# A change to a kernel

A Trainium2 kernel in Tile for eight cores. Each change is traced through the code before it is run; then its result is given, and at the end why.

## The inputs

From the reference program:

~~~python
kernel_name = 'mk_seq_postln_d1_jaxref_r4_0fdc2e'
_drawn_inputs = setup_float32
def setup_float32(seed: int=0):
    np.random.seed(seed)
    _w = jnp.asarray
    def _L0_attn_setup():
        import jax, jax.numpy as jnp
        import numpy as np
        LN_EPS = 1e-05
        def _phi(x):
            return jax.nn.elu(x) + 1.0
        key = jax.random.key(0)
        ks = jax.random.split(key, 5)
        B, N, D = (4, 2048, 256)
        s = 1.0 / np.sqrt(D)
        return {'H': jax.random.normal(ks[0], (B, N, D), dtype=jnp.float32), 'W_qkv': jax.random.normal(ks[1], (3 * D, D), dtype=jnp.float32) * s, 'b_qkv': jax.random.normal(ks[2], (3 * D,), dtype=jnp.float32) * 0.01, 'W_proj': jax.random.normal(ks[3], (D, D), dtype=jnp.float32) * s, 'b_proj': jax.random.normal(ks[4], (D,), dtype=jnp.float32) * 0.01, 'gamma': jnp.ones((D,), dtype=jnp.float32), 'beta': jnp.zeros((D,), dtype=jnp.float32)}
    _L0_attn_in = _L0_attn_setup()
    def _L0_ffn_setup():
        import jax, jax.numpy as jnp
        import numpy as np
        B, S, H = (4, 512, 256)
        E = 8
        GS = 2
        NG = E // GS
        F = int(H * 4 * (2.0 / 3.0))
        key = jax.random.key(0)
        ks = jax.random.split(key, 7)
        sc_h = 1.0 / np.sqrt(H)
        sc_f = 1.0 / np.sqrt(F)
        return {'x': jax.random.normal(ks[0], (B, S, H), dtype=jnp.float32), 'Wr': jax.random.normal(ks[1], (H, E), dtype=jnp.float32) * sc_h, 'br': jnp.zeros((E,), dtype=jnp.float32), 'W_up': jax.random.normal(ks[2], (NG, H, F), dtype=jnp.float32) * sc_h, 'b_up': jax.random.normal(ks[3], (NG, F), dtype=jnp.float32) * 0.01, 'W_down': jax.random.normal(ks[4], (E, F, H), dtype=jnp.float32) * sc_f, 'b_down': jax.random.normal(ks[5], (E, H), dtype=jnp.float32) * 0.01}
    _L0_ffn_in = _L0_ffn_setup()
    _d = {'L0_attn_H': _L0_attn_in['H'], 'L0_attn_W_qkv': _L0_attn_in['W_qkv'], 'L0_attn_b_qkv': _L0_attn_in['b_qkv'], 'L0_attn_W_proj': _L0_attn_in['W_proj'], 'L0_attn_b_proj': _L0_attn_in['b_proj'], 'L0_attn_gamma': _L0_attn_in['gamma'], 'L0_attn_beta': _L0_attn_in['beta'], 'L0_ffn_Wr': _L0_ffn_in['Wr'], 'L0_ffn_br': _L0_ffn_in['br'], 'L0_ffn_W_up': _L0_ffn_in['W_up'], 'L0_ffn_b_up': _L0_ffn_in['b_up'], 'L0_ffn_W_down': _L0_ffn_in['W_down'], 'L0_ffn_b_down': _L0_ffn_in['b_down']}
    _x0 = _d['L0_attn_H']
    _d['L0_attn_H'] = jax.random.normal(jax.random.fold_in(jax.random.key(0), 1), (1, 4096, 256), dtype=_x0.dtype)
    del _x0
    return _d
def setup_float32(seed=0):
    import zlib
    import numpy as np
    out = dict(_drawn_inputs(seed))
    spreads = {'L0_attn_gamma': (1.0, 0.2), 'L0_attn_beta': (0.0, 0.1), 'L0_ffn_br': (0.0, 0.1)}
    factors = {'L0_ffn_b_up': 25.214, 'L0_ffn_b_down': 8.0}
    for name, (base, spread) in spreads.items():
        noise = np.random.default_rng([zlib.crc32(name.encode()), seed]).standard_normal(out[name].shape)
        drawn = base * np.exp(spread * noise) if base else spread * noise
        out[name] = jnp.asarray(drawn.astype(out[name].dtype))
    for name, factor in factors.items():
        out[name] = (out[name] * factor).astype(out[name].dtype)
    return out
def setup_inputs():
    return {k: jnp.asarray(v).astype(jnp.bfloat16) for k, v in setup_float32(0).items()}
~~~

## The kernel

This version passes the check below.

~~~python
import concourse.bass as bass
from concourse import mybir
from concourse.masks import make_identity
F32 = mybir.dt.float32
BF = mybir.dt.bfloat16
ACT = mybir.ActivationFunctionType
ALU = mybir.AluOpType
AX = mybir.AxisListType
GROUPS = [list(range(8))]
LN_EPS = 1e-5
F = 682
REM = 42
M = 15
NR = 6
def input_shard_spec():
    return {"L0_attn_H": (None, ("core_a", "core_b", "hbm"), None)}
def kernel(tc, ins, outs):
    with (
        tc.sbuf_pool(name="cst", bufs=1) as cst,
        tc.sbuf_pool(name="wk", bufs=4) as wk,
        tc.psum_pool(name="pst", bufs=1) as pst,
        tc.psum_pool(name="pss", bufs=2) as pss,
    ):
        with tc.manual_schedule():
            body(tc, ins, outs, cst, wk, pst, pss)
def body(tc, ins, outs, cst, wk, pst, pss):
    nc = tc.nc
    x = ins["L0_attn_H"]
    out = outs[0]
    DV, AC, PE, PL = nc.vector, nc.scalar, nc.tensor, nc.gpsimd
    def C(shape, dt, nm):
        return cst.tile(shape, dt, name=nm)
    cnt = {"tr": 0}
    def mm(shape, dt, i):
        return pst.tile(shape, dt, name=f"mm{i}")
    def tr(shape, dt, i=None):
        if i is None:
            i = cnt["tr"] % 2
            cnt["tr"] += 1
        return pst.tile(shape, dt, name=f"tr{i}")
    def sm(shape, dt):
        return pss.tile(shape, dt, name="sm")
    wqv = ins["L0_attn_W_qkv"].rearrange("(j p) d -> p j d", p=128)
    x_sb = C([128, 4, 256], BF, "x_sb")
    nc.sync.dma_start(out=x_sb[:], in_=x[0].rearrange("(p t) d -> p t d", t=4))
    wkv_sb = C([128, 4, 256], BF, "wkv_sb")
    AC.dma_start(out=wkv_sb[:], in_=wqv[:, 2:6])
    bqz = C([128, 512], BF, "bqz")
    AC.preload_act_table_set("natural_log_exp_and_others")
    xs = C([128, 8, 256], BF, "xs")
    xv = x[0].rearrange("(a r j) d -> a j r d", a=2, r=8)
    for hh in range(4):
        nc.sync.dma_start(out=xs[32 * hh : 32 * hh + 32], in_=xv[hh % 2])
    wp_sb = C([128, 2, 256], BF, "wp_sb")
    nc.sync.dma_start(out=wp_sb[:], in_=ins["L0_attn_W_proj"].rearrange("(j p) d -> p j d", p=128))
    wq_sb = C([128, 2, 256], BF, "wq_sb")
    nc.sync.dma_start(out=wq_sb[:], in_=wqv[:, 0:2])
    bqT = C([128, 2], BF, "bqT")
    nc.sync.dma_start(out=bqT[:], in_=ins["L0_attn_b_qkv"][0:256].rearrange("(j p) -> p j", p=128))
    bpT = C([128, 2], BF, "bpT")
    nc.sync.dma_start(out=bpT[:], in_=ins["L0_attn_b_proj"].rearrange("(j p) -> p j", p=128))
    gam = C([128, 256], BF, "gam")
    nc.sync.dma_start(out=gam[:], in_=ins["L0_attn_gamma"][None, :].to_broadcast([128, 256]))
    bet = C([128, 256], BF, "bet")
    nc.sync.dma_start(out=bet[:], in_=ins["L0_attn_beta"][None, :].to_broadcast([128, 256]))
    wr_sb = C([128, 2, 8], BF, "wr_sb")
    nc.sync.dma_start(out=wr_sb[:], in_=ins["L0_ffn_Wr"].rearrange("(k p) e -> p k e", p=128))
    br_sb = C([1, 8], BF, "br_sb")
    nc.sync.dma_start(out=br_sb[:], in_=ins["L0_ffn_br"][None, :])
    bu4 = C([4, F], BF, "bu4")
    nc.sync.dma_start(out=bu4[:], in_=ins["L0_ffn_b_up"][:, :])
    ones = C([128, 512], BF, "ones")
    DV.memset(ones[:], 1.0)
    DV.memset(bqz[:], 0.0)
    AC.dma_start(out=bqz[0:1, :], in_=ins["L0_attn_b_qkv"][None, 256:768])
    one0 = C([128, 128], BF, "one0")
    DV.memset(one0[:], 0.0)
    DV.memset(one0[0:1, :], 1.0)
    epst = C([128, 1], F32, "epst")
    DV.memset(epst[:], LN_EPS)
    wur = C([128, 2, 2, 128], BF, "wur")
    DV.memset(wur[:], 0.0)
    burb = C([128, 2], BF, "burb")
    DV.memset(burb[:], 0.0)
    wT = C([128, 4, 128], BF, "wT")
    DV.memset(wT[:], 0.0)
    bd_sb = C([128, 256], BF, "bd_sb")
    DV.memset(bd_sb[:], 0.0)
    wdr = []
    for g in range(4):
        w = C([128, 2, 256], BF, f"wdr{g}")
        DV.memset(w[:], 0.0)
        wdr.append(w)
    wu = [C([128, 2, F], BF, f"wu{g}") for g in range(4)]
    wd = [C([128, 5, 2, 256], BF, f"wd{g}") for g in range(4)]
    def load_up(g):
        nc.sync.dma_start(out=wu[g][:], in_=ins["L0_ffn_W_up"][g].rearrange("(k p) f -> p k f", p=128))
        r0 = REM * (g % 3)
        nc.sync.dma_start(out=burb[r0 : r0 + REM, g // 3 : g // 3 + 1],
                          in_=ins["L0_ffn_b_up"][g, 640:682].rearrange("(p o) -> p o", o=1))
    def load_down(g):
        r0 = REM * (g % 3)
        for e in range(2):
            src = ins["L0_ffn_W_down"][2 * g + e]
            nc.sync.dma_start(out=wd[g][:, :, e, :], in_=src[0:640].rearrange("(k p) d -> p k d", p=128))
            nc.sync.dma_start(out=wdr[g][r0 : r0 + REM, e, :], in_=src[640:682])
    ident = C([128, 128], BF, "ident")
    make_identity(nc, ident[:])
    bmask = C([128, 8], F32, "bmask")
    PL.memset(bmask[:], 1.0)
    PL.affine_select(out=bmask[:], in_=bmask[:], compare_op=ALU.is_ge, fill=0.0, base=0,
                     pattern=[[-16, 8]], channel_multiplier=1)
    PL.affine_select(out=bmask[:], in_=bmask[:], compare_op=ALU.is_ge, fill=0.0, base=15,
                     pattern=[[16, 8]], channel_multiplier=-1)
    v_sb = C([128, 4, 16, 17], BF, "v_sb")
    PL.memset(v_sb[:, :, :, 16:17], 1.0)
    cm = C([128, 2, 256], BF, "cm")
    PL.memset(cm[:], -1.0 / 256)
    for j in range(2):
        blk = cm[:, j, 128 * j : 128 * j + 128]
        PL.tensor_tensor(blk, blk, ident[:], ALU.add)
    iot = C([128, M], F32, "iot")
    PL.iota(iot[:], pattern=[[1, M]], base=1, channel_multiplier=0, allow_small_or_imprecise_dtypes=True)
    Ls = [C([128, M], F32, f"L{i}") for i in range(NR)]
    PL.tensor_scalar(Ls[0][:], iot[:], 1.0 / 16, None, ALU.mult)
    lo = C([128, 1], F32, "lo0")
    PL.memset(lo[:], 0.0)
    identf = C([128, 128], F32, "identf")
    PL.tensor_copy(identf[:], ident[:])
    xa = C([128, 8, 256], BF, "xa")
    with tc.collective(replica_groups=GROUPS, shared_outs=[xa[:]], sems=1) as cc:
        (r,) = cc.sems
        inc = cc.remote_dma_broadcast_einops(xa[:], xs[:].rearrange("p s d -> p (s d)"), remote_sem=r,
                                             rearrange="R p (S t) -> S p R t")
        cc.wait_inc(r, inc, acquire=[xa[:]])
    wpp = C([128, 2, 2, 128], BF, "wpp")
    for j in range(2):
        PL.tensor_copy(wpp[:, j].rearrange("p t (c w) -> p t c w", c=4),
                       wp_sb[:, j, :].rearrange("p (c t w) -> p t c w", c=4, t=2))
    nbq = C([128, 2], F32, "nbq")
    PL.tensor_scalar(nbq[:], bqT[:], -1.0, None, ALU.mult)
    bq1 = C([128, 2], F32, "bq1")
    PL.tensor_scalar(bq1[:], bqT[:], 1.0, None, ALU.add)
    bet2 = C([128, 256], BF, "bet2")
    xb = C([128, 4, 256], F32, "xb")
    def xbeta(T):
        for u in range(2):
            sl = slice(64 * u, 64 * u + 64)
            PL.tensor_tensor(xb[sl, T, :], xa[sl, 2 * T + u, :], bet2[sl], ALU.add)
    def rstd(dst, src, n, nm):
        l = C([128, n], F32, nm)
        AC.activation(l[:], src, ACT.Ln, bias=epst[:])
        AC.activation(dst, l[:], ACT.Exp, scale=-0.5)
    def fill(ps, n):
        for _ in range(n):
            PE.matmul(ps, ones[:, 0:128], ones[:], start=True, stop=True)
    pk = [mm([128, 2, 256], F32, i) for i in range(4)]
    fill(pk[0][:].rearrange("p a b -> p (a b)"), 5)
    xT = C([128, 2, 4, 128], BF, "xT")
    wkvT = C([128, 2, 512], BF, "wkvT")
    for k in range(2):
        ps = tr([128, 4, 128], BF)
        for t in range(4):
            PE.transpose(ps[:, t, :], x_sb[:, t, k * 128 : (k + 1) * 128], ident[:])
        (DV.tensor_copy if k == 0 else AC.copy)(
            xT[:, k].rearrange("p t (c j) -> p t c j", c=4), ps[:].rearrange("p t (j c) -> p t c j", c=4))
    for k in range(2):
        ps = sm([128, 512], BF)
        for j in range(4):
            PE.transpose(ps[:, j * 128 : (j + 1) * 128], wkv_sb[:, j, k * 128 : (k + 1) * 128], ident[:])
        (DV.tensor_copy if k == 0 else AC.copy)(wkvT[:, k, :], ps[:])
    k_sb = C([128, 4, 256], BF, "k_sb")
    exs = {}
    def kvproj(t, h):
        ps = pk[2 * h + t // 2][:, t % 2, :]
        PE.matmul(ps, one0[:], bqz[:, 256 * h : 256 * h + 256], start=True, stop=False)
        for k in range(2):
            PE.matmul(ps, xT[:, k, t, :], wkvT[:, k, 256 * h : 256 * h + 256], start=False, stop=(k == 1))
    for t in range(4):
        kvproj(t, 0)
    wqT = C([128, 2, 256], BF, "wqT")
    pq = tr([128, 2, 256], BF)
    for k in range(2):
        for j in range(2):
            PE.transpose(pq[:, k, j * 128 : (j + 1) * 128], wq_sb[:, j, k * 128 : (k + 1) * 128], ident[:])
    AC.copy(wqT[:], pq[:])
    for t in range(4):
        kvproj(t, 1)
    def kmin(t):
        mn = wk.tile([128, 256], F32, name="mn")
        DV.tensor_scalar(mn[:], pk[t // 2][:, t % 2, :], 0.0, None, ALU.min)
        exs[t] = wk.tile([128, 256], F32, name="ex")
        AC.activation(exs[t][:], mn[:], ACT.Exp)
    def vcp(t):
        AC.copy(v_sb[:, t, :, 0:16], pk[2 + t // 2][:, t % 2, :].rearrange("p (h v) -> p h v", v=16))
    def kfin(t):
        DV.scalar_tensor_tensor(k_sb[:, t, :], pk[t // 2][:, t % 2, :], 0.0, exs[t][:], ALU.max, ALU.add)
    kmin(0)
    kmin(1)
    kmin(2)
    kfin(0)
    kmin(3)
    kfin(1)
    kfin(2)
    kfin(3)
    for t in range(4):
        vcp(t)
    AC.mul(bet2[:], bet[:], 0.5)
    pskv = [sm([128, 8, 17], F32) for _ in range(2)]
    def kvmm(t):
        for hf in range(2):
            PE.matmul(pskv[hf][:].rearrange("p h v -> p (h v)"), k_sb[:, t, hf * 128 : hf * 128 + 128],
                      v_sb[:, t, hf * 8 : hf * 8 + 8, :].rearrange("p h v -> p (h v)"),
                      start=(t == 0), stop=(t == 3))
    qT = C([128, 2, 4, 128], BF, "qT")
    pqs = []
    for hf in range(2):
        ps = tr([128, 512], F32)
        for k in range(2):
            PE.matmul(ps[:], wqT[:, k, hf * 128 : hf * 128 + 128], xT[:, k].rearrange("p t j -> p (t j)"),
                      start=(k == 0), stop=(k == 1))
        pqs.append(ps)
    for t in range(4):
        kvmm(t)
    for hf in range(2):
        rq = wk.tile([128, 512], F32, name="mnq")
        AC.activation(rq[:], pqs[hf][:], ACT.Relu, scale=-1.0, bias=nbq[:, hf : hf + 1])
        exs[4 + hf] = wk.tile([128, 512], F32, name="exq")
        AC.activation(exs[4 + hf][:], rq[:], ACT.Exp, scale=-1.0)
    kvp = C([128, 2, 17], F32, "kvp")
    mk = C([128, 2, 8, 17], F32, "mk")
    for hf in range(2):
        DV.tensor_tensor(mk[:, hf], pskv[hf][:], bmask[:].unsqueeze(2).to_broadcast([128, 8, 17]), ALU.mult)
    DV.tensor_reduce(kvp[:], mk[:].rearrange("p a h v -> p a v h"), AX.X, ALU.add)
    kva = C([128, 8, 34], F32, "kva")
    with tc.collective(replica_groups=GROUPS, shared_outs=[kva[:]], sems=1) as cc:
        (r,) = cc.sems
        inc = cc.remote_dma_broadcast_einops(kva[:], kvp[:].rearrange("p a b -> p (a b)"), remote_sem=r,
                                             repeat="R p f -> S p R f")
        cc.wait_inc(r, inc, acquire=[kva[:]])
    for g in range(4):
        PL.memset(wu[g][0:1, 0, 0:1], 0.0)
    for g in range(4):
        load_up(g)
    nc.sync.dma_start(out=bd_sb[0:8], in_=ins["L0_ffn_b_down"][:, :])
    for g in range(4):
        load_down(g)
    for T in range(4):
        xbeta(T)
    for hf in range(2):
        DV.scalar_tensor_tensor(qT[:, hf].rearrange("p t j -> p (t j)"), pqs[hf][:], bq1[:, hf : hf + 1], exs[4 + hf][:],
                                ALU.add, ALU.max)
    wpT = C([128, 2, 2, 256], BF, "wpT")
    psw = mm([128, 2, 256], F32, 0)
    for t2 in range(2):
        for j in range(2):
            PE.matmul(psw[:, t2, :], wpp[:, j, t2, :], cm[:, j, :], start=(j == 0), stop=(j == 1))
    AC.copy(wpT[:, :, 0, :], psw[:])
    for t2 in range(2):
        DV.scalar_tensor_tensor(wpT[:, t2, 1, :], wpT[:, t2, 0, :], 0.5, gam[:], ALU.mult, ALU.mult)
    bpc = C([1, 2, 256], BF, "bpc")
    psb = mm([1, 256], F32, 1)
    for j in range(2):
        PE.matmul(psb[:], bpT[:, j : j + 1], cm[:, j, :], start=(j == 0), stop=(j == 1))
    AC.copy(bpc[:, 0, :], psb[:])
    DV.scalar_tensor_tensor(bpc[:, 1, :], bpc[:, 0, :], 0.5, gam[0:1, :], ALU.mult, ALU.mult)
    psu = mm([128, 5, 4], BF, 2)
    for ft in range(5):
        PE.transpose(psu[:, ft, :], bu4[:, ft * 128 : ft * 128 + 128], ident[0:4, 0:4])
    bup = C([128, 5, 4], F32, "bup")
    AC.copy(bup[:], psu[:])
    pp = [mm([128, 2, 256], F32, i) for i in range(4)]
    fill(pp[3][:].rearrange("p a b -> p (a b)"), 6)
    for T in range(4):
        PE.matmul(pp[T][:].rearrange("p a b -> p (a b)"), ones[0:1, 0:128], bpc[0:1].rearrange("p a b -> p (a b)"),
                  start=True, stop=False)
    kvs = C([128, 34], F32, "kvs")
    DV.tensor_reduce(kvs[:], kva[:].rearrange("p r f -> p f r"), AX.X, ALU.add)
    kvb = C([128, 2, 8, 17], BF, "kvb")
    DV.tensor_tensor(kvb[:], kvs[:].rearrange("p (a v) -> p a v", a=2).unsqueeze(2).to_broadcast([128, 2, 8, 17]),
                     bmask[:].unsqueeze(1).unsqueeze(3).to_broadcast([128, 2, 8, 17]), ALU.mult)
    o_sb = C([128, 16, 4, 16], BF, "o_sb")
    pden = sm([128, 4, 16], F32)
    pnum = []
    for t in range(4):
        for hf in range(2):
            PE.matmul(pden[:, t, hf * 8 : hf * 8 + 8], qT[:, hf, t, :], kvb[:, hf, :, 16], start=True, stop=True)
    for hf in range(2):
        ps = tr([128, 4, 8, 16], F32)
        for t in range(4):
            PE.matmul(ps[:, t], qT[:, hf, t, :], kvb[:, hf, :, 0:16], start=True, stop=True)
        pnum.append(ps)
    dn = C([128, 4, 16], F32, "dn")
    DV.tensor_scalar(dn[:], pden[:], 1e-6, None, ALU.max)
    rc = C([128, 4, 16], F32, "rc")
    DV.reciprocal(rc[:], dn[:])
    oT = C([128, 2, 16, 32], BF, "oT")
    def omul(T):
        hs = 4 * (T % 2)
        DV.tensor_tensor(o_sb[:, 4 * T : 4 * T + 4].rearrange("p h t v -> p t h v"), pnum[T // 2][:, :, hs : hs + 4, :],
                         rc[:, :, 4 * T : 4 * T + 4].unsqueeze(3).to_broadcast([128, 4, 4, 16]), ALU.mult)
    def otr(T):
        DV.transpose(oT[:, :, 4 * T : 4 * T + 4].rearrange("p t h j -> p h t j"),
                     o_sb[:, 4 * T : 4 * T + 4].rearrange("p h (t2 t1) v -> p h t2 (t1 v)", t1=2))
    x1b = C([128, 4, 256], BF, "x1b")
    x1f = C([128, 4, 256], F32, "x1f")
    sc = C([128, 4, 256], F32, "sc")
    ss = C([128, 4], F32, "ss")
    s2 = C([128, 4], F32, "s2")
    sums = C([128, 4], F32, "sums")
    mean = C([128, 4], F32, "mean")
    msq = C([128, 4], F32, "msq")
    bia = C([128, 4], F32, "bia")
    rs1 = C([128, 4], F32, "rs1")
    rs2 = C([128, 4], F32, "rs2")
    lv = C([128, 8], F32, "lv")
    x1T = C([128, 2, 4, 128], BF, "x1T")
    def proj(T):
        for t2 in range(2):
            PE.matmul(pp[T][:].rearrange("p a b -> p (a b)"), oT[:, t2, 4 * T : 4 * T + 4, :].rearrange("p h j -> p (h j)"),
                      wpT[:, t2].rearrange("p a b -> p (a b)"), start=False, stop=(t2 == 1))
        jk = wk.tile([128, 256], F32, name="jk")
        AC.activation(jk[:], pp[T][:, 0, :], ACT.Square, scale=1.0 / 16, accum_out=ss[:, T : T + 1])
    def rs1f(T):
        AC.activation(lv[:, T : T + 1], ss[:, T : T + 1], ACT.Ln, bias=epst[:])
        AC.activation(rs1[:, T : T + 1], lv[:, T : T + 1], ACT.Exp, scale=-0.5)
    def mom(a, b):
        c = slice(a, b)
        DV.tensor_scalar(mean[:, c], sums[:, c], 1.0 / 256, None, ALU.mult)
        DV.tensor_tensor(msq[:, c], mean[:, c], mean[:, c], ALU.mult)
        DV.tensor_scalar(bia[:, c], msq[:, c], -1.0, LN_EPS / 4, ALU.mult, ALU.add)
    def rs2f(T):
        c = slice(T, T + 1)
        AC.activation(lv[:, 4 + T : 5 + T], s2[:, c], ACT.Ln, bias=bia[:, c])
        AC.activation(rs2[:, c], lv[:, 4 + T : 5 + T], ACT.Exp, scale=-0.5)
    def ln2(T):
        DV.tensor_scalar(x1b[:, T, :], sc[:, T, :], mean[:, T : T + 1], rs2[:, T : T + 1], ALU.subtract, ALU.mult)
    def xtr(P):
        ps = tr([128, 2, 2, 128], BF)
        for i in range(2):
            for k in range(2):
                PE.transpose(ps[:, k, i, :], x1b[:, 2 * P + i, k * 128 : k * 128 + 128], ident[:])
        return ps
    psl = sm([128, 4, 8], F32)
    def logits(T):
        PE.matmul(psl[:, T, :], ones[0:1, 0:128], br_sb[:], start=True, stop=False)
        for k in range(2):
            PE.matmul(psl[:, T, :], x1T[:, k, T, :], wr_sb[:, k, :], start=False, stop=(k == 1))
    def ln1d(T):
        c = slice(T, T + 1)
        DV.scalar_tensor_tensor(sc[:, T, :], pp[T][:, 1, :], rs1[:, c], xb[:, T, :], ALU.mult, ALU.add, accum_out=sums[:, c])
    def ln1a(T):
        jk = wk.tile([128, 256], F32, name="jk")
        AC.activation(jk[:], sc[:, T, :], ACT.Square, scale=1.0 / 16, accum_out=s2[:, T : T + 1])
    fl = sm([128, 512], F32)
    omul(0)
    omul(1)
    otr(0)
    otr(1)
    omul(2)
    omul(3)
    otr(2)
    otr(3)
    fill(fl[:], 4)
    proj(0)
    rs1f(0)
    proj(1)
    rs1f(1)
    ln1d(0)
    proj(2)
    rs1f(2)
    ln1a(0)
    ln1d(1)
    proj(3)
    rs1f(3)
    ln1a(1)
    mom(0, 2)
    ln1d(2)
    rs2f(0)
    rs2f(1)
    ln1d(3)
    ln1a(2)
    mom(2, 4)
    ln2(0)
    ln2(1)
    ln1a(3)
    rs2f(2)
    rs2f(3)
    fill(fl[:], 6)
    px = xtr(0)
    AC.copy(x1T[:, :, 0:2], px[:])
    logits(0)
    logits(1)
    ln2(2)
    ln2(3)
    px = xtr(1)
    DV.tensor_copy(x1T[:, :, 2:4], px[:])
    logits(2)
    logits(3)
    for g in range(4):
        PL.tensor_copy(wur[:, :, g // 3, REM * (g % 3) : REM * (g % 3) + REM], wu[g][:, :, 640:682])
    bur = C([128, 2], F32, "bur")
    PL.tensor_copy(bur[:], burb[:])
    for T in range(4):
        PL.tensor_scalar(x1f[:, T, :], sc[:, T, :], mean[:, T : T + 1], rs2[:, T : T + 1], ALU.subtract, ALU.mult)
    mx = C([128, 4], F32, "mx")
    DV.tensor_reduce(mx[:], psl[:], AX.X, ALU.max)
    lg = C([128, 4, 8], F32, "lg")
    DV.tensor_tensor(lg[:], psl[:], mx[:].unsqueeze(2).to_broadcast([128, 4, 8]), ALU.subtract)
    el = C([128, 4, 8], F32, "el")
    AC.activation(el[:], lg[:], ACT.Exp)
    AC.preload_act_table_set("silu_and_others")
    smx = C([128, 4], F32, "smx")
    DV.tensor_reduce(smx[:], el[:], AX.X, ALU.add)
    rcp = C([128, 4], F32, "rcp")
    DV.reciprocal(rcp[:], smx[:])
    S = C([128, 8, 4], F32, "S")
    DV.tensor_tensor(S[:].rearrange("p e t -> p t e"), el[:], rcp[:].unsqueeze(2).to_broadcast([128, 4, 8]), ALU.mult)
    Se = C([128, 8, 4], F32, "Se")
    with tc.collective(replica_groups=GROUPS, shared_outs=[Se[:]], sems=1) as cc:
        (r,) = cc.sems
        inc = cc.remote_dma_broadcast_einops(Se[:], S[:].rearrange("p e t -> p (e t)"), remote_sem=r,
                                             rearrange="R p (S t) -> S p R t")
        cc.wait_inc(r, inc, acquire=[Se[:]])
    Sf = Se[:].rearrange("p r t -> p (r t)")
    thr = Ls[0]
    state = {"lo": lo, "thr": thr}
    def cmp_round(rd):
        cmp = wk.tile([128, M, 32], BF, name="cmp")
        DV.tensor_tensor(cmp[:], Sf.unsqueeze(1).to_broadcast([128, M, 32]),
                         state["thr"][:].unsqueeze(2).to_broadcast([128, M, 32]), ALU.is_ge)
        cnt = wk.tile([128, M], BF, name="cnt")
        with nc.allow_low_precision("counts up to 32 are exact in bf16"):
            DV.tensor_reduce(cnt[:], cmp[:], AX.X, ALU.add)
        state["cnt"] = cnt
        if rd < NR - 1:
            PL.tensor_scalar(Ls[rd + 1][:], iot[:], 16.0 ** -(rd + 2), state["lo"][:], ALU.mult, ALU.add)
    def pe_round(rd):
        psc = sm([128, M], F32)
        PE.matmul(psc[:], ones[:, 0:128], state["cnt"][:], start=True, stop=True)
        d = 16.0 ** -(rd + 1)
        ge = wk.tile([128, M], F32, name="ge")
        n = C([128, 1], F32, f"n{rd}")
        DV.tensor_scalar(ge[:], psc[:], 511.5, 0.0, ALU.is_ge, ALU.add, accum_out=n[:])
        if rd < NR - 1:
            th2 = C([128, M], F32, f"th{rd}")
            DV.scalar_tensor_tensor(th2[:], n[:].to_broadcast([128, M]), d, Ls[rd + 1][:], ALU.mult, ALU.add)
            state["thr"] = th2
        lo2 = C([128, 1], F32, f"lo{rd+1}")
        DV.tensor_scalar(lo2[:], n[:], d, state["lo"][:], ALU.mult, ALU.add)
        state["lo"] = lo2
        if rd < NR - 1:
            cmp_round(rd + 1)
    mid = [C([128, 5, 512], BF, f"mid{g}") for g in range(4)]
    midr = C([128, 2, 512], BF, "midr")
    x1Tf = [x1T[:, k].rearrange("p t j -> p (t j)") for k in range(2)]
    ring = list(range(6))
    def bank(shape):
        i = ring.pop(0)
        return i, (tr(shape, F32, i - 4) if i >= 4 else mm(shape, F32, i))
    def up(lhs, dst, bias):
        i, ps = bank([128, 512])
        for k in range(2):
            PE.matmul(ps[:], lhs[k], x1Tf[k], start=(k == 0), stop=(k == 1))
        AC.activation(dst, ps[:], ACT.Silu, bias=bias)
        ring.append(i)
    ups = []
    for g in range(4):
        for ft in range(5):
            ups.append(([wu[g][:, k, ft * 128 : ft * 128 + 128] for k in range(2)], mid[g][:, ft, :], bup[:, ft, g : g + 1]))
        if g in (0, 3):
            p = g // 3
            ups.append(([wur[:, k, p, :] for k in range(2)], midr[:, p, :], bur[:, p : p + 1]))
    held = {}
    def down(T, g, n0, n1):
        if n0 == 0:
            held[T, g] = bank([128, 2, 256])
        pf = held[T, g][1][:].rearrange("p a b -> p (a b)")
        for ft in range(n0, n1):
            if ft < 5:
                lt, rt = mid[g][:, ft, T * 128 : T * 128 + 128], wd[g][:, ft]
            else:
                lt, rt = midr[:, g // 3, T * 128 : T * 128 + 128], wdr[g][:]
            PE.matmul(pf, lt, rt.rearrange("p a b -> p (a b)"), start=(ft == 0), stop=(ft == 5))
    plan = []
    def addu(a, b):
        for i in range(a, b):
            plan.append(lambda i=i: up(*ups[i]))
    def addd(T, g):
        for n in (0, 2, 4):
            plan.append(lambda n=n: down(T, g, n, n + 2))
    addu(0, 11)
    addd(0, 0)
    addu(11, 13)
    addd(0, 1)
    addu(13, 16)
    addd(0, 2)
    addu(16, 18)
    addd(1, 0)
    addu(18, 22)
    addd(1, 1)
    addd(0, 3)
    place = {7: 0, 10: 1, 14: 2, 18: 3, 22: 4, 26: 5}
    cmp_round(0)
    for i, q in enumerate(plan):
        q()
        if i in place:
            pe_round(place[i])
    ths = C([128, 8], F32, "ths")
    with tc.collective(replica_groups=GROUPS, shared_outs=[ths[:]], sems=1) as cc:
        (r,) = cc.sems
        inc = cc.remote_dma_broadcast_einops(ths[:].unsqueeze(2), state["lo"][:], remote_sem=r, repeat="R p f -> S p R f")
        cc.wait_inc(r, inc, acquire=[ths[:]])
    AC.preload_act_table_set("natural_log_exp_and_others")
    wgt = C([128, 4, 8], F32, "wgt")
    keep = C([128, 8, 4], F32, "keep")
    DV.tensor_tensor(keep[:], S[:], ths[:].unsqueeze(2).to_broadcast([128, 8, 4]), ALU.is_ge)
    DV.tensor_tensor(wgt[:].rearrange("p t e -> p e t"), keep[:], S[:], ALU.mult)
    mvf = C([128, 4, 2], F32, "mvf")
    rsf = C([128, 4], F32, "rsf")
    acc = [[C([128, 256], F32, f"acc{T}{e}") for e in range(2)] for T in range(4)]
    yb = [C([128, 256], F32, f"yb{T}") for T in range(4)]
    x2o = [C([128, 256], BF, f"x2o{T}") for T in range(4)]
    allo = [C([128, 8, 256], BF, f"allo{T}") for T in range(4)]
    ov = out[0].rearrange("(t hh r j) d -> t hh j r d", t=4, hh=4, r=8)
    def comb(T, g, e, src, dst=None):
        dst = acc[T][e] if dst is None else dst
        w = wgt[:, T, 2 * g + e : 2 * g + e + 1]
        ps = held[T, g][1][:, e, :]
        if src is None:
            DV.tensor_scalar(dst[:], ps, w, None, ALU.mult)
        else:
            DV.scalar_tensor_tensor(dst[:], ps, w, src, ALU.mult, ALU.add)
    def combine(T, g):
        comb(T, g, 0, x1f[:, T, :] if g == 0 else acc[T][0][:])
        comb(T, g, 1, (yb[T][:] if T else None) if g == 0 else acc[T][1][:])
        ring.append(held.pop((T, g))[0])
    def bias_down(T):
        ps = sm([128, 256], F32)
        PE.matmul(ps[:], wT[:, T, :], bd_sb[:], start=True, stop=True)
        AC.copy(yb[T][:], ps[:])
    def stats(T):
        st = wk.tile([128, 6], F32, name="stf")
        DV.bn_stats(st[:], acc[T][0][:])
        DV.bn_aggr(mvf[:, T, :], st[:])
        rstd(rsf[:, T : T + 1], mvf[:, T, 1:2], 1, f"lf{T}")
    def finish(T):
        DV.tensor_scalar(x2o[T][:], acc[T][0][:], mvf[:, T, 0:1], rsf[:, T : T + 1], ALU.subtract, ALU.mult)
        with tc.collective(replica_groups=GROUPS, shared_outs=[allo[T][:]], sems=1) as cc:
            (r,) = cc.sems
            inc = cc.remote_dma_broadcast_einops(allo[T][:], x2o[T][:], remote_sem=r, repeat="R p f -> S p R f")
            cc.wait_inc(r, inc, acquire=[allo[T][:]])
        for hh in range(4):
            (nc.sync if hh % 2 == 0 else AC).dma_start(out=ov[T, hh], in_=allo[T][32 * hh : 32 * hh + 32])
    def merge(T):
        DV.tensor_tensor(acc[T][0][:], acc[T][0][:], acc[T][1][:], ALU.add)
    combine(0, 0)
    psw = sm([8, 4, 128], F32)
    for T in range(4):
        PE.transpose(psw[:, T, :], wgt[:, T, :], identf[:])
    AC.copy(wT[0:8], psw[:])
    down(1, 2, 0, 6)
    combine(0, 1)
    down(1, 3, 0, 6)
    for T in range(4):
        bias_down(T)
    combine(0, 2)
    down(2, 0, 0, 6)
    combine(0, 3)
    down(2, 1, 0, 6)
    merge(0)
    DV.tensor_tensor(acc[0][0][:], acc[0][0][:], yb[0][:], ALU.add)
    stats(0)
    todo = [(2, 2), (2, 3), (3, 0), (3, 1), (3, 2)]
    for T in (1, 2):
        for g in range(4):
            combine(T, g)
            if g == 1:
                finish(T - 1)
            if todo:
                down(*todo.pop(0), 0, 6)
        merge(T)
        stats(T)
    i, ps = bank([128, 2, 256])
    held[3, 3] = (i, ps)
    for e in range(2):
        for ft in range(6):
            lt = mid[3][:, ft, 384:512] if ft < 5 else midr[:, 1, 384:512]
            rt = wd[3][:, ft, e, :] if ft < 5 else wdr[3][:, e, :]
            PE.matmul(ps[:, e, :], lt, rt, start=(ft == 0), stop=(ft == 5))
    combine(3, 0)
    combine(3, 1)
    finish(2)
    combine(3, 2)
    merge(3)
    comb(3, 3, 0, acc[3][0][:])
    comb(3, 3, 1, acc[3][0][:], acc[3][0])
    stats(3)
    finish(3)
~~~

## The check

Each version is built for the chip and then run in the instruction-level simulator with its race detector on. The run must end, and the outputs must be finite and agree with the reference within bounds. A version can fail by a data race, a semaphore race, a deadlock, NaN or inf, wrong values, a read of memory that it has not written, or a refusal by the build. The simulator fills memory that was never written with NaN and refuses most reads of bytes that still belong to an earlier tile. Tile gives a tile its slot at its first write; tiles of one tag take their slots in the order in which the code first writes them, while other ready work may be reordered; a deadlock over slots is found when the kernel is built.

## Change 1, to the kernel above

~~~diff
--- before.py
+++ after.py
@@ -64,9 +64,12 @@
     bet = C([128, 256], BF, "bet")
     nc.sync.dma_start(out=bet[:], in_=ins["L0_attn_beta"][None, :].to_broadcast([128, 256]))
     wr_sb = C([128, 2, 8], BF, "wr_sb")
-    nc.sync.dma_start(out=wr_sb[:], in_=ins["L0_ffn_Wr"].rearrange("(k p) e -> p k e", p=128))
+    wrv = ins["L0_ffn_Wr"].rearrange("(k p) e -> p k e", p=128)
+    wr_raw = C([128, 2, 8], BF, "wr_raw")
+    nc.sync.dma_start(out=wr_raw[:], in_=wrv)
+    br_raw = C([1, 8], BF, "br_raw")
+    nc.sync.dma_start(out=br_raw[:], in_=ins["L0_ffn_br"][None, :])
     br_sb = C([1, 8], BF, "br_sb")
-    nc.sync.dma_start(out=br_sb[:], in_=ins["L0_ffn_br"][None, :])
     bu4 = C([4, F], BF, "bu4")
     nc.sync.dma_start(out=bu4[:], in_=ins["L0_ffn_b_up"][:, :])
     ones = C([128, 512], BF, "ones")
@@ -86,24 +89,22 @@
     DV.memset(wT[:], 0.0)
     bd_sb = C([128, 256], BF, "bd_sb")
     DV.memset(bd_sb[:], 0.0)
-    wdr = []
-    for g in range(4):
-        w = C([128, 2, 256], BF, f"wdr{g}")
-        DV.memset(w[:], 0.0)
-        wdr.append(w)
+    wdr = C([128, 3, 256], BF, "wdr")
+    DV.memset(wdr[:], 0.0)
     wu = [C([128, 2, F], BF, f"wu{g}") for g in range(4)]
     wd = [C([128, 5, 2, 256], BF, f"wd{g}") for g in range(4)]
     def load_up(g):
         nc.sync.dma_start(out=wu[g][:], in_=ins["L0_ffn_W_up"][g].rearrange("(k p) f -> p k f", p=128))
-        r0 = REM * (g % 3)
-        nc.sync.dma_start(out=burb[r0 : r0 + REM, g // 3 : g // 3 + 1],
-                          in_=ins["L0_ffn_b_up"][g, 640:682].rearrange("(p o) -> p o", o=1))
+        for i in range(2 if g == 3 else 1):
+            r0 = REM * (g % 3 + i)
+            nc.sync.dma_start(out=burb[r0 : r0 + REM, g // 3 : g // 3 + 1],
+                              in_=ins["L0_ffn_b_up"][g, 640:682].rearrange("(p o) -> p o", o=1))
     def load_down(g):
-        r0 = REM * (g % 3)
         for e in range(2):
             src = ins["L0_ffn_W_down"][2 * g + e]
             nc.sync.dma_start(out=wd[g][:, :, e, :], in_=src[0:640].rearrange("(k p) d -> p k d", p=128))
-            nc.sync.dma_start(out=wdr[g][r0 : r0 + REM, e, :], in_=src[640:682])
+            r0, j = (REM * g, e) if g < 3 else (REM * e, 2)
+            nc.sync.dma_start(out=wdr[r0 : r0 + REM, j, :], in_=src[640:682])
     ident = C([128, 128], BF, "ident")
     make_identity(nc, ident[:])
     bmask = C([128, 8], F32, "bmask")
@@ -127,6 +128,13 @@
     PL.memset(lo[:], 0.0)
     identf = C([128, 128], F32, "identf")
     PL.tensor_copy(identf[:], ident[:])
+    sel = C([128, 3, 128], BF, "sel")
+    PL.memset(sel[:], 1.0)
+    for j in range(3):
+        PL.affine_select(out=sel[:, j], in_=sel[:, j], compare_op=ALU.is_ge, fill=0.0, base=3 * REM * j,
+                         pattern=[[1, 128]], channel_multiplier=-REM)
+        PL.affine_select(out=sel[:, j], in_=sel[:, j], compare_op=ALU.is_ge, fill=0.0, base=REM - 1 - 3 * REM * j,
+                         pattern=[[-1, 128]], channel_multiplier=REM)
     xa = C([128, 8, 256], BF, "xa")
     with tc.collective(replica_groups=GROUPS, shared_outs=[xa[:]], sems=1) as cc:
         (r,) = cc.sems
@@ -137,10 +145,17 @@
     for j in range(2):
         PL.tensor_copy(wpp[:, j].rearrange("p t (c w) -> p t c w", c=4),
                        wp_sb[:, j, :].rearrange("p (c t w) -> p t c w", c=4, t=2))
+    for lo_, hi_, e0 in ((0, 3, 0), (3, 6, 1)):
+        PL.tensor_copy(wr_sb[:, :, lo_:hi_], wr_raw[:, :, e0:6:2])
+        PL.tensor_copy(br_sb[:, lo_:hi_], br_raw[:, e0:6:2])
+    PL.tensor_copy(wr_sb[:, :, 6:8], wr_raw[:, :, 6:8])
+    PL.tensor_copy(br_sb[:, 6:8], br_raw[:, 6:8])
     nbq = C([128, 2], F32, "nbq")
     PL.tensor_scalar(nbq[:], bqT[:], -1.0, None, ALU.mult)
     bq1 = C([128, 2], F32, "bq1")
     PL.tensor_scalar(bq1[:], bqT[:], 1.0, None, ALU.add)
+    bqf = C([128, 2], F32, "bqf")
+    PL.tensor_copy(bqf[:], bqT[:])
     bet2 = C([128, 256], BF, "bet2")
     xb = C([128, 4, 256], F32, "xb")
     def xbeta(T):
@@ -183,7 +198,6 @@
     for k in range(2):
         for j in range(2):
             PE.transpose(pq[:, k, j * 128 : (j + 1) * 128], wq_sb[:, j, k * 128 : (k + 1) * 128], ident[:])
-    AC.copy(wqT[:], pq[:])
     for t in range(4):
         kvproj(t, 1)
     def kmin(t):
@@ -197,6 +211,7 @@
         DV.scalar_tensor_tensor(k_sb[:, t, :], pk[t // 2][:, t % 2, :], 0.0, exs[t][:], ALU.max, ALU.add)
     kmin(0)
     kmin(1)
+    AC.copy(wqT[:], pq[:])
     kmin(2)
     kfin(0)
     kmin(3)
@@ -205,7 +220,6 @@
     kfin(3)
     for t in range(4):
         vcp(t)
-    AC.mul(bet2[:], bet[:], 0.5)
     pskv = [sm([128, 8, 17], F32) for _ in range(2)]
     def kvmm(t):
         for hf in range(2):
@@ -222,11 +236,14 @@
         pqs.append(ps)
     for t in range(4):
         kvmm(t)
+    rq = [wk.tile([128, 512], F32, name="mnq") for _ in range(2)]
     for hf in range(2):
-        rq = wk.tile([128, 512], F32, name="mnq")
-        AC.activation(rq[:], pqs[hf][:], ACT.Relu, scale=-1.0, bias=nbq[:, hf : hf + 1])
         exs[4 + hf] = wk.tile([128, 512], F32, name="exq")
-        AC.activation(exs[4 + hf][:], rq[:], ACT.Exp, scale=-1.0)
+    DV.tensor_scalar(rq[1][:], pqs[1][:], bqf[:, 1:2], 0.0, ALU.add, ALU.min)
+    AC.activation(exs[5][:], rq[1][:], ACT.Exp)
+    AC.activation(rq[0][:], pqs[0][:], ACT.Relu, scale=-1.0, bias=nbq[:, 0:1])
+    AC.activation(exs[4][:], rq[0][:], ACT.Exp, scale=-1.0)
+    AC.mul(bet2[:], bet[:], 0.5)
     kvp = C([128, 2, 17], F32, "kvp")
     mk = C([128, 2, 8, 17], F32, "mk")
     for hf in range(2):
@@ -242,12 +259,20 @@
         PL.memset(wu[g][0:1, 0, 0:1], 0.0)
     for g in range(4):
         load_up(g)
-    nc.sync.dma_start(out=bd_sb[0:8], in_=ins["L0_ffn_b_down"][:, :])
+    for i in range(2):
+        nc.sync.dma_start(out=bd_sb[3 * i : 3 * i + 3], in_=ins["L0_ffn_b_down"][0:6].rearrange("(g e) d -> e g d", e=2)[i])
+    nc.sync.dma_start(out=bd_sb[6:8], in_=ins["L0_ffn_b_down"][6:8])
     for g in range(4):
         load_down(g)
     for T in range(4):
         xbeta(T)
-    for hf in range(2):
+    for g in range(4):
+        for i in range(2 if g == 3 else 1):
+            c0 = REM * (g % 3 + i)
+            PL.tensor_copy(wur[:, :, g // 3, c0 : c0 + REM], wu[g][:, :, 640:682])
+    bur = C([128, 2], F32, "bur")
+    PL.tensor_copy(bur[:], burb[:])
+    for hf in (1, 0):
         DV.scalar_tensor_tensor(qT[:, hf].rearrange("p t j -> p (t j)"), pqs[hf][:], bq1[:, hf : hf + 1], exs[4 + hf][:],
                                 ALU.add, ALU.max)
     wpT = C([128, 2, 2, 256], BF, "wpT")
@@ -256,24 +281,18 @@
         for j in range(2):
             PE.matmul(psw[:, t2, :], wpp[:, j, t2, :], cm[:, j, :], start=(j == 0), stop=(j == 1))
     AC.copy(wpT[:, :, 0, :], psw[:])
-    for t2 in range(2):
-        DV.scalar_tensor_tensor(wpT[:, t2, 1, :], wpT[:, t2, 0, :], 0.5, gam[:], ALU.mult, ALU.mult)
     bpc = C([1, 2, 256], BF, "bpc")
     psb = mm([1, 256], F32, 1)
     for j in range(2):
         PE.matmul(psb[:], bpT[:, j : j + 1], cm[:, j, :], start=(j == 0), stop=(j == 1))
     AC.copy(bpc[:, 0, :], psb[:])
-    DV.scalar_tensor_tensor(bpc[:, 1, :], bpc[:, 0, :], 0.5, gam[0:1, :], ALU.mult, ALU.mult)
     psu = mm([128, 5, 4], BF, 2)
     for ft in range(5):
         PE.transpose(psu[:, ft, :], bu4[:, ft * 128 : ft * 128 + 128], ident[0:4, 0:4])
     bup = C([128, 5, 4], F32, "bup")
     AC.copy(bup[:], psu[:])
     pp = [mm([128, 2, 256], F32, i) for i in range(4)]
-    fill(pp[3][:].rearrange("p a b -> p (a b)"), 6)
-    for T in range(4):
-        PE.matmul(pp[T][:].rearrange("p a b -> p (a b)"), ones[0:1, 0:128], bpc[0:1].rearrange("p a b -> p (a b)"),
-                  start=True, stop=False)
+    fill(pp[3][:].rearrange("p a b -> p (a b)"), 5)
     kvs = C([128, 34], F32, "kvs")
     DV.tensor_reduce(kvs[:], kva[:].rearrange("p r f -> p f r"), AX.X, ALU.add)
     kvb = C([128, 2, 8, 17], BF, "kvb")
@@ -290,10 +309,17 @@
         for t in range(4):
             PE.matmul(ps[:, t], qT[:, hf, t, :], kvb[:, hf, :, 0:16], start=True, stop=True)
         pnum.append(ps)
+    DV.scalar_tensor_tensor(bpc[:, 1, :], bpc[:, 0, :], 0.5, gam[0:1, :], ALU.mult, ALU.mult)
+    fill(pp[3][:].rearrange("p a b -> p (a b)"), 2)
+    for T in range(4):
+        PE.matmul(pp[T][:].rearrange("p a b -> p (a b)"), ones[0:1, 0:128], bpc[0:1].rearrange("p a b -> p (a b)"),
+                  start=True, stop=False)
     dn = C([128, 4, 16], F32, "dn")
     DV.tensor_scalar(dn[:], pden[:], 1e-6, None, ALU.max)
     rc = C([128, 4, 16], F32, "rc")
     DV.reciprocal(rc[:], dn[:])
+    for t2 in range(2):
+        DV.scalar_tensor_tensor(wpT[:, t2, 1, :], wpT[:, t2, 0, :], 0.5, gam[:], ALU.mult, ALU.mult)
     oT = C([128, 2, 16, 32], BF, "oT")
     def omul(T):
         hs = 4 * (T % 2)
@@ -352,55 +378,72 @@
     def ln1a(T):
         jk = wk.tile([128, 256], F32, name="jk")
         AC.activation(jk[:], sc[:, T, :], ACT.Square, scale=1.0 / 16, accum_out=s2[:, T : T + 1])
+    eps4 = C([128, 1], F32, "eps4")
+    DV.memset(eps4[:], LN_EPS / 4)
+    mv1 = C([128, 2, 2], F32, "mv1")
+    def bn1(T):
+        st = wk.tile([128, 6], F32, name="st")
+        DV.bn_stats(st[:], sc[:, T, :])
+        return st
+    def lnexp(dst, src, bias, lv_):
+        AC.activation(lv_, src, ACT.Ln, bias=bias)
+        AC.activation(dst, lv_, ACT.Exp, scale=-0.5)
     fl = sm([128, 512], F32)
     omul(0)
     omul(1)
     otr(0)
+    omul(2)
     otr(1)
-    omul(2)
     omul(3)
     otr(2)
     otr(3)
-    fill(fl[:], 4)
     proj(0)
     rs1f(0)
     proj(1)
     rs1f(1)
     ln1d(0)
+    ln1d(1)
     proj(2)
-    rs1f(2)
-    ln1a(0)
-    ln1d(1)
     proj(3)
-    rs1f(3)
-    ln1a(1)
-    mom(0, 2)
+    lnexp(rs1[:, 2:4], ss[:, 2:4], epst[:], lv[:, 2:4])
+    st0 = bn1(0)
+    st1 = bn1(1)
+    DV.bn_aggr(mv1[:, 0, :], st0[:])
+    DV.bn_aggr(mv1[:, 1, :], st1[:])
+    DV.tensor_copy(mean[:, 0:2], mv1[:, :, 0])
+    lnexp(rs2[:, 0:2], mv1[:, :, 1], eps4[:], lv[:, 4:6])
     ln1d(2)
-    rs2f(0)
-    rs2f(1)
     ln1d(3)
     ln1a(2)
-    mom(2, 4)
     ln2(0)
     ln2(1)
     ln1a(3)
+    mom(2, 4)
+    fill(fl[:], 5)
     rs2f(2)
     rs2f(3)
-    fill(fl[:], 6)
     px = xtr(0)
     AC.copy(x1T[:, :, 0:2], px[:])
     logits(0)
     logits(1)
     ln2(2)
     ln2(3)
+    x1Th = [[x1T[:, k, 2 * P : 2 * P + 2].rearrange("p t j -> p (t j)") for k in range(2)] for P in range(2)]
+    first = [mm([128, 512], F32, i) for i in range(4)]
+    def up_half(ft, P):
+        for k in range(2):
+            PE.matmul(first[ft][:, 256 * P : 256 * P + 256], wu[0][:, k, ft * 128 : ft * 128 + 128], x1Th[P][k],
+                      start=(k == 0), stop=(k == 1))
+    for ft in range(3):
+        up_half(ft, 0)
     px = xtr(1)
-    DV.tensor_copy(x1T[:, :, 2:4], px[:])
+    DV.tensor_copy(x1T[:, 0, 2:4], px[:, 0])
+    AC.copy(x1T[:, 1, 2:4], px[:, 1])
+    up_half(3, 0)
     logits(2)
     logits(3)
-    for g in range(4):
-        PL.tensor_copy(wur[:, :, g // 3, REM * (g % 3) : REM * (g % 3) + REM], wu[g][:, :, 640:682])
-    bur = C([128, 2], F32, "bur")
-    PL.tensor_copy(bur[:], burb[:])
+    for ft in range(4):
+        up_half(ft, 1)
     for T in range(4):
         PL.tensor_scalar(x1f[:, T, :], sc[:, T, :], mean[:, T : T + 1], rs2[:, T : T + 1], ALU.subtract, ALU.mult)
     mx = C([128, 4], F32, "mx")
@@ -455,13 +498,16 @@
     midr = C([128, 2, 512], BF, "midr")
     x1Tf = [x1T[:, k].rearrange("p t j -> p (t j)") for k in range(2)]
     ring = list(range(6))
+    done = {0, 1, 2, 3}
     def bank(shape):
         i = ring.pop(0)
         return i, (tr(shape, F32, i - 4) if i >= 4 else mm(shape, F32, i))
     def up(lhs, dst, bias):
-        i, ps = bank([128, 512])
-        for k in range(2):
-            PE.matmul(ps[:], lhs[k], x1Tf[k], start=(k == 0), stop=(k == 1))
+        i, ps = bank([128, 512]) if first is None or not first else (ring.pop(0), first.pop(0))
+        if i not in done:
+            for k in range(2):
+                PE.matmul(ps[:], lhs[k], x1Tf[k], start=(k == 0), stop=(k == 1))
+        done.discard(i)
         AC.activation(dst, ps[:], ACT.Silu, bias=bias)
         ring.append(i)
     ups = []
@@ -477,18 +523,15 @@
             held[T, g] = bank([128, 2, 256])
         pf = held[T, g][1][:].rearrange("p a b -> p (a b)")
         for ft in range(n0, n1):
-            if ft < 5:
-                lt, rt = mid[g][:, ft, T * 128 : T * 128 + 128], wd[g][:, ft]
-            else:
-                lt, rt = midr[:, g // 3, T * 128 : T * 128 + 128], wdr[g][:]
-            PE.matmul(pf, lt, rt.rearrange("p a b -> p (a b)"), start=(ft == 0), stop=(ft == 5))
+            PE.matmul(pf, mid[g][:, ft, T * 128 : T * 128 + 128], wd[g][:, ft].rearrange("p a b -> p (a b)"),
+                      start=(ft == 0), stop=(ft == 4))
     plan = []
     def addu(a, b):
         for i in range(a, b):
             plan.append(lambda i=i: up(*ups[i]))
     def addd(T, g):
         for n in (0, 2, 4):
-            plan.append(lambda n=n: down(T, g, n, n + 2))
+            plan.append(lambda n=n: down(T, g, n, min(n + 2, 5)))
     addu(0, 11)
     addd(0, 0)
     addu(11, 13)
@@ -500,9 +543,9 @@
     addu(18, 22)
     addd(1, 1)
     addd(0, 3)
-    place = {7: 0, 10: 1, 14: 2, 18: 3, 22: 4, 26: 5}
+    place = {5: 0, 9: 1, 14: 2, 18: 3, 22: 4, 27: 5}
     cmp_round(0)
-    for i, q in enumerate(plan):
+    for i, q in enumerate(plan[:34]):
         q()
         if i in place:
             pe_round(place[i])
@@ -516,6 +559,12 @@
     keep = C([128, 8, 4], F32, "keep")
     DV.tensor_tensor(keep[:], S[:], ths[:].unsqueeze(2).to_broadcast([128, 8, 4]), ALU.is_ge)
     DV.tensor_tensor(wgt[:].rearrange("p t e -> p e t"), keep[:], S[:], ALU.mult)
+    psw = sm([8, 4, 128], F32)
+    for T in range(4):
+        PE.transpose(psw[:, T, :], wgt[:, T, :], identf[:])
+    AC.copy(wT[0:8], psw[:])
+    for q in plan[34:]:
+        q()
     mvf = C([128, 4, 2], F32, "mvf")
     rsf = C([128, 4], F32, "rsf")
     acc = [[C([128, 256], F32, f"acc{T}{e}") for e in range(2)] for T in range(4)]
@@ -525,7 +574,8 @@
     ov = out[0].rearrange("(t hh r j) d -> t hh j r d", t=4, hh=4, r=8)
     def comb(T, g, e, src, dst=None):
         dst = acc[T][e] if dst is None else dst
-        w = wgt[:, T, 2 * g + e : 2 * g + e + 1]
+        slot = 3 * e + g if g < 3 else 6 + e
+        w = wgt[:, T, slot : slot + 1]
         ps = held[T, g][1][:, e, :]
         if src is None:
             DV.tensor_scalar(dst[:], ps, w, None, ALU.mult)
@@ -535,9 +585,17 @@
         comb(T, g, 0, x1f[:, T, :] if g == 0 else acc[T][0][:])
         comb(T, g, 1, (yb[T][:] if T else None) if g == 0 else acc[T][1][:])
         ring.append(held.pop((T, g))[0])
-    def bias_down(T):
+    midw = C([128, 3, 512], BF, "midw")
+    wTf = wT[:].rearrange("p t j -> p (t j)")
+    def rem_gate(j):
+        ps = sm([128, 512], F32)
+        PE.matmul(ps[:], sel[:, j], wTf, start=True, stop=True)
+        DV.tensor_tensor(midw[:, j], midr[:, j // 2], ps[:], ALU.mult)
+    def rem_down(T):
         ps = sm([128, 256], F32)
-        PE.matmul(ps[:], wT[:, T, :], bd_sb[:], start=True, stop=True)
+        PE.matmul(ps[:], wT[:, T, :], bd_sb[:], start=True, stop=False)
+        for j in range(3):
+            PE.matmul(ps[:], midw[:, j, T * 128 : T * 128 + 128], wdr[:, j], start=False, stop=(j == 2))
         AC.copy(yb[T][:], ps[:])
     def stats(T):
         st = wk.tile([128, 6], F32, name="stf")
@@ -555,19 +613,18 @@
     def merge(T):
         DV.tensor_tensor(acc[T][0][:], acc[T][0][:], acc[T][1][:], ALU.add)
     combine(0, 0)
-    psw = sm([8, 4, 128], F32)
+    rem_gate(0)
+    rem_gate(1)
+    down(1, 2, 0, 5)
+    combine(0, 1)
+    rem_gate(2)
+    down(1, 3, 0, 5)
     for T in range(4):
-        PE.transpose(psw[:, T, :], wgt[:, T, :], identf[:])
-    AC.copy(wT[0:8], psw[:])
-    down(1, 2, 0, 6)
-    combine(0, 1)
-    down(1, 3, 0, 6)
-    for T in range(4):
-        bias_down(T)
+        rem_down(T)
     combine(0, 2)
-    down(2, 0, 0, 6)
+    down(2, 0, 0, 5)
     combine(0, 3)
-    down(2, 1, 0, 6)
+    down(2, 1, 0, 5)
     merge(0)
     DV.tensor_tensor(acc[0][0][:], acc[0][0][:], yb[0][:], ALU.add)
     stats(0)
@@ -578,16 +635,14 @@
             if g == 1:
                 finish(T - 1)
             if todo:
-                down(*todo.pop(0), 0, 6)
+                down(*todo.pop(0), 0, 5)
         merge(T)
         stats(T)
     i, ps = bank([128, 2, 256])
     held[3, 3] = (i, ps)
     for e in range(2):
-        for ft in range(6):
-            lt = mid[3][:, ft, 384:512] if ft < 5 else midr[:, 1, 384:512]
-            rt = wd[3][:, ft, e, :] if ft < 5 else wdr[3][:, e, :]
-            PE.matmul(ps[:, e, :], lt, rt, start=(ft == 0), stop=(ft == 5))
+        for ft in range(5):
+            PE.matmul(ps[:, e, :], mid[3][:, ft, 384:512], wd[3][:, ft, e, :], start=(ft == 0), stop=(ft == 4))
     combine(3, 0)
     combine(3, 1)
     finish(2)
~~~

### Trace

1. The hunks in order.
   - `wr_raw`, `br_raw` take the router DMAs; PL later fills `wr_sb`, `br_sb` in permuted expert order.
   - `wdr` becomes one [128,3,256] tile; group 3's remainder bias and down rows move.
   - `sel` [128,3,128] is built by `affine_select`. `bqf` is added.
   - `AC.copy(wqT...)`, `AC.mul(bet2...)`, the `wur`/`bur` copies, `wpT[...,1,:]`, `bpc[:,1]` and its four seeding matmuls move.
   - q's half 1 uses DV add/min instead of AC Relu.
   - `bd_sb` rows are permuted.
   - LN1 for T=0,1 uses bn_stats; fills shrink.
   - `first` tiles (tags mm0 to mm3) take four up projections in halves; `px` of the second pair is evacuated by DV and AC.
   - `down` has five steps; remainders go through `rem_gate`/`rem_down` (tag sm). `psw` moves before `plan[34:]`.

2. Router permutation. Copies give slots 0..2 from `0:6:2` = 0,2,4, slots 3..5 from `1:6:2` = 1,3,5, and 6,7 unchanged. All eight columns of both tiles are written before `logits` reads them. `comb` uses `slot = 3 * e + g` for g<3: expert 2g+e sits at 3e+g. For g=3, slot 6+e is expert 6+e. Threshold search treats each slot alone, and `ths`, `S`, `wgt` share the slot order. `bd_sb[3i:3i+3]` receives rows i, i+2, i+4, then 6:8. The three orders agree.

3. `sel`: the two conditions keep m with 0 <= 126j + m - 42k <= 41, so k = 3j + m//42. For j=0 column 0 picks slot 0, column 84 slot 2, columns 126,127 slot 3. For j=1: slots 3,4,5, then 6. For j=2: slot 6 for columns 0..41, slot 7 for 42..83, then rows 8 and 9 of `wT`, which the memset left zero. Do columns 126,127 leak a gate? `wur` and `burb` are zero there, so `midr` is silu(0)=0, and `wdr` is zero too. No leak.

4. Remainder rows. g<3: `wdr[42g:42g+42, e]` matches `midr[:,0]` rows 42g and gate j=e. g=3: rows 42e at index 2; `wur` pair 1 is filled at columns 0 and 42 (loop i=0,1), and `burb` column 1 at partitions 0 and 42. `midw[:,2]` uses `midr[:, 1]`. Products are complete for all eight experts, and `yb` carries them: it is added after merge for T=0 and seeds acc[T][1] for T=1,2,3. Each expert counts once.

5. `rem_gate` operands: lhsT [128,128], rhs [128,512] bf16, output 512 fp32, exactly one bank. The multiply reads one PSUM input and one SBUF input on VectorE, which the Trainium skill's PSUM page permits. `wT` rows 8 to 127 are zeroed and 0 to 7 are copied from `psw` before use. Legal and written.

6. `first`. Could a second `start=True` in one bank destroy the first half? `up_half(ft,0)` completes k=0,1 in columns 0:256 before `up_half(ft,1)` starts in 256:512. The Trainium skill's PSUM page says the start flag clears bits over the bank, not data, and no later matmul accumulates into 0:256. The half survives. `up` then: trip 0 has ring.pop=0, first[0], in `done`, so only Silu; trips 1 to 3 alike, matching ups 0..3 (g=0, ft 0..3). Trip 4 finds `first` empty, calls `bank`, gets 4 (tr0), not in `done`. When bank 0 returns, `done` has been emptied. Indexing holds.

7. Slots of mm0..mm3: `pp[T]` is last read by `ln1d(T)`; all four are emitted before `first` is written, and those reads do not wait on `up_half`. tr0/tr1 counts are unchanged: xT, pq, pqs, pnum, px. The late `wqT` copy holds tr0 until after two AC exps, which need only pk and DV; pqs[1] is behind it with no cycle. `first[3]` is written after `xtr(1)`, which waits on ln2(2), ln2(3), independent of mm3. Closed.

8. sm, two slots. First-write order from `pden` on: pden, fl, psl, psc0..5, psw, gate0, gate1, gate2, rem_down 0..3. gate2 waits for the gate0 multiply on DV, which precedes comb(0,1) there. `psw` comes after the rounds: plan has 40 entries, the 22 ups end at index 33, the last `place` key is 27. `plan[34:]` contains only downs (1,1) and (0,3). With four held, two ring banks serve the last ups and then these two downs; combine(0,0) frees one for (1,2). No deadlock.

9. LN1. bn_aggr gives mean and variance; `rs2 = (var + eps/4)^-0.5` equals the old E[x²]-mean²+eps/4. mean[:,0:2], mean[:,2:4], rs2 are each written before `ln2` and `x1f`. AC order rs1[2:4], rs2[0:2], ln1a(2), ln1a(3) against DV order bn1, ln1d(2), ln1d(3), ln2 makes no cycle. `eps4` is memset earlier.

10. q half 1: min(q+b,0) then exp; the final max with q+b+1 is the same function. `bqf` is written by PL earlier. Tags mnq and exq have four buffers, two tiles each. `bet2` is written before `xbeta` reads it.

11. Second `px`: `DV.tensor_copy(x1T[:, 0, 2:4], px[:, 0])` and `AC.copy(x1T[:, 1, 2:4], px[:, 1])` read one 1 KiB tile, one bank. The Trainium skill's PSUM page says even two reads by different engines collide. Are they ordered? Tile tracks banks within a tensor and serializes a same-bank pair of two engines, adding the semaphore itself; no critical section disables it. This closes. Elsewhere, AC Square and `ln1d` on pp are chained through rs1, and the DV min and `qT` follow on one engine.

12. Moved work. `bpc[:,1]` precedes its matmuls; `fill` on pp[3] is overwritten by the `start=True` seed. `wpT[...,1,:]` precedes proj. PL's early `wur` copies wait on sync-queue loads, whose own prerequisite is an earlier PL memset; no loop. `down` steps 0-2, 2-4, 4-5 stop at ft==4, and the last (3,3) does too.

13. Weighing: no fault is established. The riskiest new access is the split `px` read, closed by Tile's same-bank serialization; the next is the two-group bank in `first`, closed by sequential groups. The forecast is a pass.

Verdict before the run: it passes the check (chance of passing: 86 in 100).

### Result

The version passed the check.

## Why change 1 passed

A near version read memory that it had not written, or went out of bounds:

~~~text
concourse.bass_interp.WorkerFailure: Worker process crashed during simulation: 1 (exit code 1), 2 (exit code 1), 3 (exit code 1), 4 (exit code 1), 5 (exit code 1), 6 (exit code 1), 7 (exit code 1), 8 (exit code 1)
Worker 1 raised RuntimeError: Attempt to read data for sbuf tensor bpc_408 (id: 80) accessed memory that's partially uninitialized
(The other workers' errors are in this exception's `raised`, and on stderr.)
~~~

From that version to this one:

~~~diff
--- before.py
+++ after.py
@@ -310,9 +310,9 @@
             PE.matmul(ps[:, t], qT[:, hf, t, :], kvb[:, hf, :, 0:16], start=True, stop=True)
         pnum.append(ps)
+    DV.scalar_tensor_tensor(bpc[:, 1, :], bpc[:, 0, :], 0.5, gam[0:1, :], ALU.mult, ALU.mult)
     fill(pp[3][:].rearrange("p a b -> p (a b)"), 2)
     for T in range(4):
         PE.matmul(pp[T][:].rearrange("p a b -> p (a b)"), ones[0:1, 0:128], bpc[0:1].rearrange("p a b -> p (a b)"),
                   start=True, stop=False)
-    DV.scalar_tensor_tensor(bpc[:, 1, :], bpc[:, 0, :], 0.5, gam[0:1, :], ALU.mult, ALU.mult)
     dn = C([128, 4, 16], F32, "dn")
     DV.tensor_scalar(dn[:], pden[:], 1e-6, None, ALU.max)
~~~

The near version shows one place that could break: the moved seeding of the projection banks. `AC.copy(bpc[:, 0, :], psb[:])` fills 256 of the 512 elements of `bpc`. `DV.scalar_tensor_tensor(bpc[:, 1, :], bpc[:, 0, :], 0.5, gam[0:1, :], ALU.mult, ALU.mult)` fills the other 256. Each of the four seeding matmuls takes all 512 through `bpc[0:1].rearrange("p a b -> p (a b)")`.

In the passing version the DV line is written before those matmuls. Dependencies follow the order in which the code writes accesses, so the matmuls wait for both writers.

The near version has the same DV line after the loop. The matmuls then have no earlier writer of half 1 to wait for, and the late write becomes a write after a read. The message reports `bpc_408` as "partially uninitialized", which fits one half written. It names no instruction; the reader is one of the seeding matmuls, since the only other reader of `bpc` takes the written half.

The deciding rule comes from the stated check (memory must be written before it is read), confirmed by the message. What the near version would compute on a chip is not run.

The trace in hindsight. Step 12 decided this place: "`bpc[:,1]` precedes its matmuls", though in one clause and without counting the 512 elements read.

Step 1 is partly false: "fills shrink". Those on `fl` go from 4 + 6 = 10 to 5, but those on `pp[3]` go from 6 to 5 + 2 = 7. Group 3's remainder bias also does not move: it stays at partitions 0 to 41 and gains a second copy at 42 to 83, as step 4 has it.

Step 7 is false in "independent of mm3": `ln2(3)` reads `sc[:, 3]`, which `ln1d(3)` makes from `pp[3]`, a tile of that tag. It depends on the old tile, not on `first[3]`, so no cycle follows.

Step 9 is loose: what equals the old E[x²]-mean²+eps/4 is var + eps/4, the argument of the power, not `rs2` itself.

The pass settles the slot doubts of steps 7 and 8 at the build, and the written-bit doubt of step 6 for the simulator only; the chip is not run. Step 11 rests on Tile's same-bank serialization.

To carry over. When a change moves the write of one part of a tile, or moves a reader that takes the whole tile, check that every part's writer still stands in the code before that reader.
